# A change to a kernel

A Trainium2 kernel in raw Bass. Each change is traced through the code before it is run; then its result is given, and at the end why.

## The kernel

This version passes the check below. Parts that the changes do not touch are left out, as marked.

~~~python
import concourse.bass as bass
from concourse import mybir
TOKENS, D, KP, S, R, E, HID = 1024, 256, 768, 64, 512, 4, 1024
SEQ = 16
P = 128
G = TOKENS // P
HT = TOKENS // 2
DC, KC, RC, HC = D // P, KP // P, R // P, HID // P
TOPK = 2
NT = (TOPK * TOKENS + E * (P - 1)) // P
NTP = NT + 1
EPS = 1e-5
C_IDENT, C_IOTA, C_TRI, C_ONES = 0, 128, 256, 384
# ... lines 14 to 17 left out
C_PAD = C_TOK1 + G
C_ORDER = C_PAD + 1
C_RESET = C_ORDER + E * 2 * E
C_NEGHALF = C_RESET + E * G
C_COLS = C_NEGHALF + G
V_B1, V_GB, V_LD, V_RB1, V_RW2 = 0, DC, 2 * DC, 3 * DC, 3 * DC + RC
V_COLS = V_RW2 + RC * E
def tower(nc, xT, w1, w2, b2, bw, cw, gw, rw1, rb2, we1, be1, we2, be2, vecs, consts, out):
# ... lines 26 to 28 left out
    AX = mybir.AxisListType
    BASE = 16512
    KB = 1024
    def place(name, shape, at, dt=f32):
        return nc.alloc_sbuf_tensor_at(name, [P] + shape, dt, offset=BASE + int(at * KB))
    w1e_hi = place("w1e_hi", [E, DC, HID], 0, f32r)
    w1e_raw = place("w1e_raw", [E, DC, HID], 32)
    w1e_lo = place("w1e_lo", [E, DC, HID], 32, f32r)
    w2e_hi = place("w2e_hi", [E, HC, D], 64, f32r)
    w2e_raw = place("w2e_raw", [E, HC, D], 96)
    w2e_lo = place("w2e_lo", [E, HC, D], 96, f32r)
    x_hi = place("x_hi", [KC, TOKENS], 64, f32r)
    w1_hi = place("w1_hi", [KC, D], 88, f32r)
    x_raw = place("x_raw", [KC, TOKENS], 96)
# ... lines 43 to 58 stand in the diff
    cst = place("cst", [C_COLS], 149)
    vec = place("vec", [V_COLS], 151.75)
    rb2_bc = place("rb2_bc", [E], 151.875)
    decay = place("decay", [DC], 151.90625)
# ... lines 63 to 71 left out
    rw1_hi = place("rw1_hi", [DC, R], 152.75, f32r)
    rw1_raw = place("rw1_raw", [DC, R], 156.75)
    rw1_lo = place("rw1_lo", [DC, R], 156.75, f32r)
    gw_hi = place("gw_hi", [DC, D], 160.75, f32r)
    gw_raw = place("gw_raw", [DC, D], 162.75)
    gw_lo = place("gw_lo", [DC, D], 162.75, f32r)
    w2_hi = place("w2_hi", [DC, D], 164.75, f32r)
    w2_raw = place("w2_raw", [DC, D], 166.75)
    w2_lo = place("w2_lo", [DC, D], 166.75, f32r)
    cw_hi = place("cw_hi", [D], 168.75, f32r)
    cw_raw = place("cw_raw", [D], 169.75)
    cw_lo = place("cw_lo", [D], 169.75, f32r)
    bw_st = place("bw_st", [DC, 2 * S], 170.75, f32r)
    bw_raw = place("bw_raw", [DC, S], 206.75)
    h = place("h", [G, D], 171.75)
    xn = place("xn", [G, D], 179.75)
    h1_hi = place("h1_hi", [DC, TOKENS], 187.75, f32r)
    h1_raw = place("h1_raw", [DC, TOKENS], 195.75)
# ... lines 90 to 109 stand in the diff
    tstart = place("tstart", [E], RT + 2.0625)
    reach = place("reach", [NTP, E - 1], RT + 2.125)
    e_f = place("e_f", [NTP], RT + 2.375)
# ... lines 113 to 118 left out
    hi2 = place("hi2", [2 * G], RT + 3.25)
    lo2 = place("lo2", [2 * G], RT + 3.3125)
    vals = place("vals", [2 * G, 3], RT + 3.375)
# ... lines 122 to 130 stand in the diff
    xg_lo = place("xg_lo", [2, DC, P], 177.75, f32r)
    hpre = place("hpre", [2, HID], 179.75)
    hT_hi = place("hT_hi", [2, HC, P], 187.75, f32r)
    hT_raw = place("hT_raw", [2, HC, P], 195.75)
    hT_lo = place("hT_lo", [2, HC, P], 195.75, f32r)
    xg = place("xg", [2, D], 203.75)
    xn_rows = nc.dram_tensor("xn_rows", [TOKENS, D], f32, kind="Internal").ap()
# ... lines 138 to 145 stand in the diff
    wsm_hi_ok, wsm_ok = sem("wsm_hi_ok"), sem("wsm_ok")
    w1e_hi_ok, w1e_ok = sem("w1e_hi_ok"), sem("w1e_ok")
    w2e_hi_ok, w2e_ok = sem("w2e_hi_ok"), sem("w2e_ok")
# ... lines 149 to 155 stand in the diff
    c_done, attn_ok, attnT_done, h2_ok = sem("c_done"), sem("attn_ok"), sem("attnT_done"), sem("h2_ok")
    router_done, rh_hi_ok, rh_ok = sem("router_done"), sem("rh_hi_ok"), sem("rh_ok")
    rh_used, logitsT_ok, logits_done, rw2_ok = sem("rh_used"), sem("logitsT_ok"), sem("logits_done"), sem("rw2_ok")
    shifted_ok, exp_ok, mask_ok, counts_done = sem("shifted_ok"), sem("exp_ok"), sem("mask_ok"), sem("counts_done")
    onehot_ok, table_done, emap_ok, idx_ok = sem("onehot_ok"), sem("table_done"), sem("emap_ok"), sem("idx_ok")
    xn_stored, h2_stored, zero_ok = sem("xn_stored"), sem("h2_stored"), sem("zero_ok")
# ... lines 162 to 165 left out
    y_ok, yw_ok, scattered = sem("y_ok"), sem("yw_ok"), sem("scattered")
    dve_step = sem("dve_step")
    ident = cst[:, C_IDENT:C_IDENT + P]
    def half(k):
        return slice(k * HT, (k + 1) * HT)
    def rows(g):
# ... lines 172 to 187 stand in the diff
            sp.dma_start(gw_raw[:, :, :], gw.rearrange("(c p) n -> p c n", p=P)).then_inc(mid_in, 16)
            sp.dma_start(rw1_raw[:, :, :], rw1.rearrange("(c p) n -> p c n", p=P)).then_inc(mid_in, 16)
            sp.dma_start(rb2_bc[:, :], rb2.partition_broadcast(P)).then_inc(mid_in, 16)
            for e in range(E):
                sp.dma_start(w1e_raw[:, e], we1[e].rearrange("(c p) n -> p c n", p=P)).then_inc(w1e_in[e], 16)
            sp.dma_start(be2_bc[:, :, :], be2.partition_broadcast(P)).then_inc(be_in, 16)
            sp.wait_ge(embed_done, 2 * DC)
            for e in range(E):
                sp.dma_start(w2e_raw[:, e], we2[e].rearrange("(c p) n -> p c n", p=P)).then_inc(w2e_in[e], 16)
            sp.wait_ge(zero_ok, 1)
            sp.dma_start(out[TOKENS:TOKENS + P, :], zero[:, :]).then_inc(h2_stored, 16)
            for k in range(2):
                gs = slice(4 * k, 4 * k + 4)
                sp.wait_ge(h2_ok, 4 * (k + 1))
                sp.dma_start(out[half(k), :].rearrange("(g p) n -> p g n", p=P), h[:, gs, :]).then_inc(h2_stored, 16)
                sp.wait_ge(xn_v_ok, 4 + 2 * (k + 1))
                sp.wait_ge(xn_a_ok, 4 + 2 * (k + 1))
                sp.dma_start(xn_rows[half(k), :].rearrange("(g p) n -> p g n", p=P), xn[:, gs, :]).then_inc(xn_stored, 16)
            sp.wait_ge(rh_used, 2 * RC)
# ... lines 207 to 213 stand in the diff
                nc.gpsimd.tensor_tensor(rstd[:, 4 * k:4 * k + 4], veps[:, 4 * k:4 * k + 4],
# ... lines 215 to 231 stand in the diff
                w2e_low(e)
            pool.wait_ge(idx_ok, 1)
# ... lines 234 to 258 left out
        @block.scalar
        def _(act):
# ... lines 261 to 293 stand in the diff
                    nc.scalar.activation(xn[:, g, :], h[:, g, :], ACT.Identity, bias=shift[:, g:g + 1],
                                         scale=rstd[:, g:g + 1]).then_inc(xn_a_ok, 1)
            def xT_high(n):
# ... lines 297 to 349 stand in the diff
            def gelu(j, par, first):
                for n in range(2):
# ... lines 352 to 386 left out
        def _(dve):
            steps = [0]
            V = nc.vector
            def then(ins):
                steps[0] += 1
                ins.then_inc(dve_step, 1)
# ... lines 393 to 416 stand in the diff
                for g in gs:
                    last = V.bn_stats(stats[:, g, :], h[:, g, :])
                then(last)
                for g in gs:
                    last = V.bn_aggr(mv[:, g, :], stats[:, g, :])
                then(last)
                V.tensor_scalar(veps[:, 4 * k:4 * k + 4], mv[:, 4 * k:4 * k + 4, 1], EPS, None,
                                ALU.add).then_inc(veps_ok, 1)
                dve.wait_ge(rstd_ok, n + 1)
                V.scalar_tensor_tensor(shift[:, 4 * k:4 * k + 4], mv[:, 4 * k:4 * k + 4, 0], -1.0,
                                       rstd[:, 4 * k:4 * k + 4], ALU.mult, ALU.mult).then_inc(shift_ok, 1)
                for g in gs[0:2]:
                    V.tensor_scalar(xn[:, g, :], h[:, g, :], mv[:, g, 0:1], rstd[:, g:g + 1], ALU.subtract,
                                    ALU.mult).then_inc(xn_v_ok, 1)
            def xT_low(n):
                k = n % 2
# ... lines 433 to 483 stand in the diff
                return steps[0]
            def up(ap, n):
                return ap.unsqueeze(2).broadcast_to([P, ap.shape[1], n])
            def lead(ap, n):
                return ap.unsqueeze(1).broadcast_to([P, n, ap.shape[1]])
# ... lines 489 to 512 stand in the diff
            then(V.tensor_reduce(lsum[:, :], ex[:, :, :], AX.X, ALU.add))
            then(V.reciprocal(lrec[:, :], lsum[:, :]))
            V.tensor_tensor(pr[:, :, :], ex[:, :, :], up(lrec[:, :], E), ALU.mult)
# ... lines 516 to 548 left out
            V.tensor_tensor(oh_hi[:, :, :], up(hi2[:, :], NTP), lead(cst[:, C_IOTA20:C_IOTA20 + NTP], 2 * G),
                            ALU.is_equal)
            for a in range(2):
                V.tensor_copy(vals[:, a * G:(a + 1) * G, 0], cst[:, C_TOK1:C_TOK1 + G])
# ... lines 553 to 570 stand in the diff
            V.tensor_copy(e_of_tile[:, :], e_f[:, :]).then_inc(emap_ok, 1)
            dve.wait_ge(table_done, 1)
            then(V.tensor_copy(tab[:, :, :], bank[0][:, 0:3 * NTP].rearrange("p (k j) -> p k j", k=3)))
            V.tensor_scalar(gather_idx[:, :], tab[:, 0, :], -1.0, 0.0, ALU.add, ALU.max).then_inc(idx_ok, 1)
# ... lines 575 to 626 left out
        def _(pe):
            T = nc.tensor
            def three(dst, st_hi, st_lo, mv_hi, mv_lo, first, last):
# ... lines 630 to 656 stand in the diff
                    for g in range(4 * k, 4 * k + 4):
                        if g % 4 < 2:
                            pe.wait_ge(xn_v_ok, 2 * n + g % 4 + 1)
                        else:
# ... lines 661 to 746 stand in the diff
                    pe.wait_ge(xg_ok, j)
                for c in range(DC):
                    ins = T.transpose(bank[3][:, c * P:(c + 1) * P], xg[:, par, c * P:(c + 1) * P], ident)
                ins.then_inc(xgT_done, 1)
# ... lines 751 to 772 left out
            def down_proj(j, par, first):
# ... lines 774 to 776 left out
                for hc in range(HC):
# ... lines 778 to 781 left out
                    ins = three(bank[par][:, 0:D], hT_hi[:, par, hc, :], hT_lo[:, par, hc, :], w_hi, w_lo,
                                hc == 0, hc == HC - 1)
# ... lines 784 to 797 stand in the diff
                for par in range(2):
                    i = 2 * m + par
# ... lines 800 to 816 left out
    xT = a["x"].reshape(64, 3, gh, 16, gh, 16).transpose(1, 3, 5, 0, 2, 4).reshape(KC, P, TOKENS)
# ... lines 818 to 824 left out
    consts = np.concatenate([
        np.eye(P), one * (p + 1), p[:, None] < p[None, :], np.ones((P, P)), one * (P * np.arange(1, NT + 1)),
        one * np.arange(NTP), one * (P * np.arange(G)), p[:, None] + P * np.arange(G) + 1, p[:, None] + TOKENS + 1,
        one * np.stack([e[None, :] > e[:, None], e[None, :] < e[:, None]], axis=1).reshape(1, -1),
        one * (np.arange(E * G) % G != 0), np.full((P, G), -0.5)], axis=1).astype(np.float32)
# ... lines 830 to 842 left out
~~~

## The check

Each version is built for the chip and then run in the instruction-level simulator with its race detector on. The run must end, and the outputs must be finite and agree with the reference within bounds. A version can fail by a data race, a semaphore race, a deadlock, NaN or inf, wrong values, a read of memory that it has not written, or a refusal by the build. The simulator fills memory that was never written with NaN and refuses most reads of bytes that still belong to an earlier tile. The race detector takes semaphore waits and drains, with what follows from them, as order. Queue order serves between TensorE's matmuls and transposes, except in the row-tile case below; on another engine it does not order a compute instruction's write after an earlier compute instruction's read, whatever the distance. It also counts as data races, when nothing orders them, two engines on one PSUM bank and 32-partition quadrant, reads included; two matmuls from different row tiles of one tiling mode into one bank and quadrant; and two Pool instructions in which different Q7 cores both read or both write the same 16 partitions, the cores being counted from each operand's start partition. A wait on an engine's compute instruction covers its earlier compute instructions. Most reads of SBUF or PSUM bytes last written under another tensor's name are refused, padding included.

## Change 1, to the kernel above

~~~diff
--- before.py
+++ after.py
@@ -43,16 +43,17 @@
     x_lo = place("x_lo", [KC, TOKENS], 96, f32r)
     w1_raw = place("w1_raw", [KC, D], 120)
     w1_lo = place("w1_lo", [KC, D], 120, f32r)
-    scan_out = place("scan_out", [DC, TOKENS], 64)
-    bu_hi = place("bu_hi", [TOKENS], 80, f32r)
-    bu_lo = place("bu_lo", [TOKENS], 84, f32r)
+    bu_hi = place("bu_hi", [TOKENS], 72, f32r)
+    bu_lo = place("bu_lo", [TOKENS], 76, f32r)
+    scan_out = place("scan_out", [DC, TOKENS], 80)
     gate = place("gate", [DC, TOKENS], 88)
+    carry = place("carry", [HT], 126)
+    powers = place("powers", [DC, SEQ], 207.25)
     rh_hi = place("rh_hi", [4, HT], 128, f32r)
     rh_raw = place("rh_raw", [4, HT], 136)
     rh_lo = place("rh_lo", [4, HT], 136, f32r)
     rw2_st = place("rw2_st", [RC, P], 203.75, f32r)
     logitsT = place("logitsT", [TOKENS], 164.75)
-    warm = place("warm", [P + HT], 179.75, mybir.dt.bfloat16)
     be1_bc = place("be1_bc", [E, HID], 128)
     be2_bc = place("be2_bc", [E, D], 144)
     b2_bc = place("b2_bc", [D], 148)
@@ -90,20 +91,20 @@
     h1_lo = place("h1_lo", [DC, TOKENS], 195.75, f32r)
     xT_hi = place("xT_hi", [DC, TOKENS], 187.75, f32r)
     xT_lo = place("xT_lo", [DC, TOKENS], 195.75, f32r)
-    carry = place("carry", [HT], 64 + 8)
-    powers = place("powers", [DC, SEQ], 64 + 10)
     zero = place("zero", [D], 205.75)
+    unused = place("unused", [1], 207.5)
+    CH = 168.75
+    lg = place("lg", [G, E], CH)
+    lmax = place("lmax", [G], CH + .125)
+    lsum = place("lsum", [G], CH + .15625)
+    lrec = place("lrec", [G], CH + .1875)
+    ex = place("ex", [G, E], CH + .25)
+    pr = place("pr", [G, E], CH + .375)
+    beats = place("beats", [G, E, 2, E], CH + .5)
+    rank = place("rank", [G, E], CH + 1.5)
+    mask = place("mask", [E, G], CH + 1.625)
+    incl = place("incl", [E, G], CH + 1.75)
     RT = 152.75
-    lg = place("lg", [G, E], RT)
-    lmax = place("lmax", [G], RT + .125)
-    lsum = place("lsum", [G], RT + .15625)
-    lrec = place("lrec", [G], RT + .1875)
-    ex = place("ex", [G, E], RT + .25)
-    pr = place("pr", [G, E], RT + .375)
-    beats = place("beats", [G, E, 2, E], RT + .5)
-    rank = place("rank", [G, E], RT + 1.5)
-    mask = place("mask", [E, G], RT + 1.625)
-    incl = place("incl", [E, G], RT + 1.75)
     full = place("full", [E, G], RT + 1.875)
     ntile = place("ntile", [E], RT + 2)
     base = place("base", [E], RT + 2.03125)
@@ -122,9 +123,9 @@
     thr_ge = place("thr_ge", [2 * G, NT], RT + 3.75)
     oh_hi = place("oh_hi", [2 * G, NTP], RT + 5)
     tab_rhs = place("tab_rhs", [2 * G, 3, NTP], RT + 6.25, f32r)
-    oh_lo = place("oh_lo", [2 * G, P], RT + 10, f32r)
-    tab = place("tab", [3, NTP], RT + 18)
-    padz = place("padz", [NTP], RT + 18.25)
+    oh_lo = place("oh_lo", [2 * G, P], 187.75, f32r)
+    tab = place("tab", [3, NTP], RT + 10)
+    padz = place("padz", [NTP], RT + 10.25)
     y = place("y", [2, D], 171.75)
     y_w = place("y_w", [2, D], 173.75)
     xg_hi = place("xg_hi", [2, DC, P], 175.75, f32r)
@@ -138,8 +139,8 @@
     bank = [nc.alloc_psum_tensor(f"bank{i}", [P, 512], f32) for i in range(8)]
     def sem(name):
         return nc.alloc_semaphore(name)
-    x_in = [sem(f"x_in{k}") for k in range(KC)]
-    vec_in, small_in, mid_in, be_in = sem("vec_in"), sem("small_in"), sem("mid_in"), sem("be_in")
+    x_in = [sem(f"x_in{n}") for n in range(2 * KC)]
+    vec_in, w2_in, cst_in, mid_in, be_in = sem("vec_in"), sem("w2_in"), sem("cst_in"), sem("mid_in"), sem("be_in")
     w1e_in = [sem(f"w1e_in{e}") for e in range(E)]
     w2e_in = [sem(f"w2e_in{e}") for e in range(E)]
     x_hi_ok, x_ok = sem("x_hi_ok"), sem("x_ok")
@@ -149,7 +150,7 @@
     embed_done, silu_done, h1_ok = sem("embed_done"), sem("silu_done"), sem("h1_ok")
     tok_done, h_ok = sem("tok_done"), sem("h_ok")
     veps_ok, rstd_ok, shift_ok = sem("veps_ok"), sem("rstd_ok"), sem("shift_ok")
-    xn_v_ok, xn_a_ok, warm_ok = sem("xn_v_ok"), sem("xn_a_ok"), sem("warm_ok")
+    xn_v_ok, xn_a_ok, rw1_ok = sem("xn_v_ok"), sem("xn_a_ok"), sem("rw1_ok")
     xnT_done, xT_hi_ok, xT_ok = sem("xnT_done"), sem("xT_hi_ok"), sem("xT_ok")
     bu_done, bu_hi_ok, bu_ok = sem("bu_done"), sem("bu_hi_ok"), sem("bu_ok")
     gate_done, gate_ok, decay_ok = sem("gate_done"), sem("gate_ok"), sem("decay_ok")
@@ -172,16 +173,19 @@
         return slice(g * P, (g + 1) * P)
     def bf(ap):
         return ap.bitcast(f32)
+    RB = (4, 5, 1)
     FULL = range(4, 18)
     with nc.Block() as block:
         @block.sync
         def _(sp):
             for k in range(KC):
-                sp.dma_start(x_raw[:, k, :], xT[k, :, :]).then_inc(x_in[k], 16)
+                sp.dma_start(x_raw[:, k, half(0)], xT[k, :, half(0)]).then_inc(x_in[k], 16)
                 sp.dma_start(w1_raw[:, k, :], w1[k * P:(k + 1) * P, :]).then_inc(x_in[k], 16)
-            sp.dma_start(w2_raw[:, :, :], w2.rearrange("(c p) n -> p c n", p=P)).then_inc(small_in, 16)
-            sp.dma_start(b2_bc[:, :], b2.partition_broadcast(P)).then_inc(small_in, 16)
-            sp.dma_start(cst[:, :], consts[:, :]).then_inc(small_in, 16)
+            sp.dma_start(w2_raw[:, :, :], w2.rearrange("(c p) n -> p c n", p=P)).then_inc(w2_in, 16)
+            for k in range(KC):
+                sp.dma_start(x_raw[:, k, half(1)], xT[k, :, half(1)]).then_inc(x_in[KC + k], 16)
+            sp.dma_start(b2_bc[:, :], b2.partition_broadcast(P)).then_inc(cst_in, 16)
+            sp.dma_start(cst[:, :], consts[:, :]).then_inc(cst_in, 16)
             sp.dma_start(bw_raw[:, :, :], bw.rearrange("(c p) n -> p c n", p=P)).then_inc(mid_in, 16)
             sp.dma_start(cw_raw[0:S, :], cw[:, :]).then_inc(mid_in, 16)
             sp.dma_start(cw_raw[S:2 * S, :], cw[:, :]).then_inc(mid_in, 16)
@@ -207,7 +211,6 @@
             sp.dma_start(be1_bc[:, :, :], be1.partition_broadcast(P)).then_inc(be_in, 16)
         @block.gpsimd
         def _(pool):
-            nc.gpsimd.memset(zero[:, :], 0.0).then_inc(zero_ok, 1)
             def inverse_deviation(n):
                 k = n % 2
                 pool.wait_ge(veps_ok, n + 1)
@@ -215,17 +218,23 @@
                                         cst[:, C_NEGHALF:C_NEGHALF + 4], ALU.pow).then_inc(rstd_ok, 1)
             def w1e_low(e):
                 pool.wait_ge(w1e_hi_ok, e + 1)
-                nc.gpsimd.tensor_tensor(w1e_lo[:, e], w1e_raw[:, e], bf(w1e_hi[:, e]), ALU.subtract).then_inc(w1e_ok, 1)
+                for c in range(DC):
+                    nc.gpsimd.tensor_tensor(w1e_lo[:, e, c], w1e_raw[:, e, c], bf(w1e_hi[:, e, c]),
+                                            ALU.subtract).then_inc(w1e_ok, 1)
             def w2e_low(e):
-                pool.wait_ge(w2e_hi_ok, e + 1)
-                nc.gpsimd.tensor_tensor(w2e_lo[:, e], w2e_raw[:, e], bf(w2e_hi[:, e]), ALU.subtract).then_inc(w2e_ok, 1)
-            pool.wait_ge(small_in, 48)
+                for s in (slice(0, 4), slice(4, 8)):
+                    pool.wait_ge(w2e_hi_ok, 2 * e + s.start // 4 + 1)
+                    nc.gpsimd.tensor_tensor(w2e_lo[:, e, s], w2e_raw[:, e, s], bf(w2e_hi[:, e, s]),
+                                            ALU.subtract).then_inc(w2e_ok, 1)
+            pool.wait_ge(cst_in, 32)
             inverse_deviation(0)
+            pool.wait_ge(wsm_hi_ok, 6)
+            nc.gpsimd.tensor_tensor(rw1_lo[:, :, :], rw1_raw[:, :, :], bf(rw1_hi[:, :, :]), ALU.subtract).then_inc(rw1_ok, 1)
             inverse_deviation(1)
             w1e_low(0)
             w1e_low(1)
+            inverse_deviation(2)
             w1e_low(2)
-            inverse_deviation(2)
             inverse_deviation(3)
             w1e_low(3)
             for e in range(E):
@@ -261,33 +270,27 @@
             def hi_part(dst, src, done):
                 nc.scalar.activation(dst, src, ACT.Copy).then_inc(done, 1)
             act.dma_start(vec[:, :], vecs[:, :]).then_inc(vec_in, 16)
-            for k in range(KC):
-                act.wait_ge(x_in[k], 32)
-                nc.scalar.activation(w1_hi[:, k, :], w1_raw[:, k, :], ACT.Copy)
-                hi_part(x_hi[:, k, :], x_raw[:, k, :], x_hi_ok)
-            act.wait_ge(small_in, 48)
-            hi_part(w2_hi[:, :, :], w2_raw[:, :, :], wsm_hi_ok)
-            act.wait_ge(vec_in, 16)
-            for k in range(2):
-                for oc in range(DC):
-                    act.wait_ge(embed_done, k * DC + oc + 1)
-                    b = bank[k * DC + oc]
-                    nc.scalar.activation(h1_raw[:, oc, half(k)], b[:, :], ACT.Silu, bias=vec[:, V_B1 + oc:V_B1 + oc + 1])
-                    nc.scalar.activation(h1_hi[:, oc, half(k)], b[:, :], ACT.Silu,
-                                         bias=vec[:, V_B1 + oc:V_B1 + oc + 1]).then_inc(silu_done, 1)
-            act.wait_ge(mid_in, 96)
-            hi_part(bw_st[:, :, 0:S], bw_raw[:, :, :], wsm_hi_ok)
-            hi_part(gw_hi[:, :, :], gw_raw[:, :, :], wsm_hi_ok)
-            hi_part(cw_hi[:, :], cw_raw[:, :], wsm_hi_ok)
-            act.wait_ge(rw2_ok, 1)
-            hi_part(rw2_st[:, :, 0:E], vec[:, V_RW2:V_RW2 + RC * E].rearrange("p (c e) -> p c e", e=E), wsm_hi_ok)
-            nc.scalar.activation(decay[:, :], vec[:, V_LD:V_LD + DC], ACT.Sigmoid).then_inc(decay_ok, 1)
+            def table(fn):
+                nc.scalar.activation(unused[:, :], vec[:, 0:1], fn)
+            def x_high(hf, k):
+                n = hf * KC + k
+                act.wait_ge(x_in[n], 32 if hf == 0 else 16)
+                if hf == 0:
+                    nc.scalar.activation(w1_hi[:, k, :], w1_raw[:, k, :], ACT.Copy)
+                hi_part(x_hi[:, k, half(hf)], x_raw[:, k, half(hf)], x_hi_ok)
+            def silu(k, oc):
+                act.wait_ge(embed_done, k * DC + oc + 1)
+                b = bank[k * DC + oc]
+                nc.scalar.activation(h1_raw[:, oc, half(k)], b[:, :], ACT.Silu, bias=vec[:, V_B1 + oc:V_B1 + oc + 1])
+                nc.scalar.activation(h1_hi[:, oc, half(k)], b[:, :], ACT.Silu,
+                                     bias=vec[:, V_B1 + oc:V_B1 + oc + 1]).then_inc(silu_done, 1)
             def w1e_high(e):
                 act.wait_ge(w1e_in[e], 16)
                 hi_part(w1e_hi[:, e], w1e_raw[:, e], w1e_hi_ok)
             def w2e_high(e):
                 act.wait_ge(w2e_in[e], 16)
-                hi_part(w2e_hi[:, e], w2e_raw[:, e], w2e_hi_ok)
+                for s in (slice(0, 4), slice(4, 8)):
+                    hi_part(w2e_hi[:, e, s], w2e_raw[:, e, s], w2e_hi_ok)
             def normalise(n):
                 act.wait_ge(shift_ok, n + 1)
                 for g in range(4 * (n % 2) + 2, 4 * (n % 2) + 4):
@@ -297,53 +300,86 @@
                 for c in range(DC):
                     act.wait_ge(xnT_done, n * DC + c + 1)
                     hi_part(xT_hi[:, c, half(n % 2)], bank[(n % 2) * DC + c][:, :], xT_hi_ok)
-            w1e_high(0)
-            w1e_high(1)
-            normalise(0)
-            normalise(1)
-            xT_high(0)
-            w1e_high(2)
-            xT_high(1)
             def bu_high(k):
                 act.wait_ge(bu_done, k + 1)
-                hi_part(bu_hi[:, half(k)], bank[4 + k][:, :], bu_hi_ok)
+                hi_part(bu_hi[:, half(k)], bank[2 * k][:, :], bu_hi_ok)
             def gates(k, oc):
                 act.wait_ge(gate_done, k * DC + oc + 1)
-                nc.scalar.activation(gate[:, oc, half(k)], bank[6 + oc][:, :], ACT.Sigmoid,
+                nc.scalar.activation(gate[:, oc, half(k)], bank[4 + 2 * k + oc][:, :], ACT.Sigmoid,
                                      bias=vec[:, V_GB + oc:V_GB + oc + 1]).then_inc(gate_ok, 1)
-            bu_high(0)
-            bu_high(1)
-            gates(0, 0)
-            gates(0, 1)
-            gates(1, 0)
-            gates(1, 1)
-            w1e_high(3)
-            hi_part(rw1_hi[:, :, :], rw1_raw[:, :, :], wsm_hi_ok)
-            act.wait_ge(attn_ok, 2 * DC)
-            w2e_high(0)
-            normalise(2)
-            w2e_high(1)
-            normalise(3)
-            xT_high(2)
-            w2e_high(2)
-            xT_high(3)
-            for n in range(2 * RC):
+            def router(n):
                 rc = n % RC
                 act.wait_ge(router_done, n + 1)
                 if n >= 4:
                     act.wait_ge(rh_used, n - 3)
                 for dst in (rh_raw, rh_hi):
-                    ins = nc.scalar.activation(dst[:, n % 4, :], bank[4 + n % 4][:, :], ACT.Gelu,
+                    ins = nc.scalar.activation(dst[:, n % 4, :], bank[RB[n % 3]][:, :], ACT.Gelu,
                                                bias=vec[:, V_RB1 + rc:V_RB1 + rc + 1])
                 ins.then_inc(rh_hi_ok, 1)
-                if n % RC == 1 and n > RC:
-                    act.wait_ge(rh_used, RC)
-                    nc.scalar.activation(logitsT[0:2 * E, half(0)], bank[0][0:2 * E, :], ACT.Copy).then_inc(logitsT_ok, 1)
+            act.wait_ge(vec_in, 16)
+            nc.scalar.activation(decay[:, :], vec[:, V_LD:V_LD + DC], ACT.Sigmoid).then_inc(decay_ok, 1)
+            for k in range(KC):
+                x_high(0, k)
+            table(ACT.Silu)
+            x_high(1, 0)
+            act.wait_ge(w2_in, 16)
+            hi_part(w2_hi[:, :, :], w2_raw[:, :, :], wsm_hi_ok)
+            x_high(1, 1)
+            x_high(1, 2)
+            x_high(1, 3)
+            silu(0, 0)
+            silu(0, 1)
+            x_high(1, 4)
+            x_high(1, 5)
+            act.wait_ge(mid_in, 96)
+            hi_part(bw_st[:, :, 0:S], bw_raw[:, :, :], wsm_hi_ok)
+            hi_part(gw_hi[:, :, :], gw_raw[:, :, :], wsm_hi_ok)
+            hi_part(cw_hi[:, :], cw_raw[:, :], wsm_hi_ok)
+            act.wait_ge(rw2_ok, 1)
+            hi_part(rw2_st[:, :, 0:E], vec[:, V_RW2:V_RW2 + RC * E].rearrange("p (c e) -> p c e", e=E), wsm_hi_ok)
+            hi_part(rw1_hi[:, :, :], rw1_raw[:, :, :], wsm_hi_ok)
+            silu(1, 0)
+            normalise(0)
+            silu(1, 1)
+            xT_high(0)
+            table(ACT.Sigmoid)
+            bu_high(0)
+            gates(0, 0)
+            gates(0, 1)
+            w1e_high(0)
+            normalise(1)
+            w1e_high(1)
+            xT_high(1)
+            bu_high(1)
+            gates(1, 0)
+            gates(1, 1)
+            table(ACT.Gelu)
+            w1e_high(2)
+            normalise(2)
+            w1e_high(3)
+            xT_high(2)
+            w2e_high(0)
+            router(0)
+            router(1)
+            normalise(3)
+            router(2)
+            xT_high(3)
+            router(3)
+            w2e_high(1)
+            router(4)
+            act.wait_ge(attn_ok, 2 * DC)
+            w2e_high(2)
+            router(5)
+            act.wait_ge(rh_used, RC)
+            nc.scalar.activation(logitsT[0:2 * E, half(0)], bank[0][0:2 * E, :], ACT.Copy).then_inc(logitsT_ok, 1)
+            router(6)
+            router(7)
             act.wait_ge(rh_used, 2 * RC)
-            nc.scalar.activation(logitsT[0:2 * E, half(1)], bank[1][0:2 * E, :], ACT.Copy).then_inc(logitsT_ok, 1)
-            act.wait_ge(shifted_ok, 1)
+            nc.scalar.activation(logitsT[0:2 * E, half(1)], bank[2][0:2 * E, :], ACT.Copy).then_inc(logitsT_ok, 1)
+            act.wait_ge(shifted_ok, 2)
             nc.scalar.activation(ex[:, :, :], lg[:, :, :], ACT.Exp).then_inc(exp_ok, 1)
             w2e_high(3)
+            table(ACT.Gelu)
             def xg_high(j, par):
                 act.wait_ge(xgT_done, j + 1)
                 hi_part(xg_hi[:, par], bank[3][:, 0:D].rearrange("p (c t) -> p c t", c=DC), xg_hi_ok)
@@ -393,24 +429,20 @@
                 dve.wait_ge(dve_step, steps[0])
             def lo_part(dst, src, hi, done):
                 V.tensor_tensor(dst, src, bf(hi), ALU.subtract).then_inc(done, 1)
-            V.memset(warm[:, :], 0.0).then_inc(warm_ok, 1)
+            V.memset(zero[:, :], 0.0).then_inc(zero_ok, 1)
+            then(V.memset(carry[:, :], 1.0))
+            V.memset(carry[:, :].rearrange("p (b t) -> p b t", t=SEQ)[:, :, 0:1], 0.0)
             V.memset(bf(rw2_st[:, :, :]), 0.0).then_inc(rw2_ok, 1)
-            for k in range(KC):
-                dve.wait_ge(x_hi_ok, k + 1)
-                V.tensor_tensor(w1_lo[:, k, :], w1_raw[:, k, :], bf(w1_hi[:, k, :]), ALU.subtract)
-                lo_part(x_lo[:, k, :], x_raw[:, k, :], x_hi[:, k, :], x_ok)
-            dve.wait_ge(wsm_hi_ok, 1)
-            lo_part(w2_lo[:, :, :], w2_raw[:, :, :], w2_hi[:, :, :], wsm_ok)
-            for k in range(2):
+            then(V.memset(powers[:, :, :], 1.0))
+            def x_low(hf, k):
+                dve.wait_ge(x_hi_ok, hf * KC + k + 1)
+                if hf == 0:
+                    V.tensor_tensor(w1_lo[:, k, :], w1_raw[:, k, :], bf(w1_hi[:, k, :]), ALU.subtract)
+                lo_part(x_lo[:, k, half(hf)], x_raw[:, k, half(hf)], x_hi[:, k, half(hf)], x_ok)
+            def h1_low(k):
                 for oc in range(DC):
                     dve.wait_ge(silu_done, k * DC + oc + 1)
                     lo_part(h1_lo[:, oc, half(k)], h1_raw[:, oc, half(k)], h1_hi[:, oc, half(k)], h1_ok)
-            dve.wait_ge(wsm_hi_ok, 5)
-            lo_part(rw2_st[:, :, E:2 * E], vec[:, V_RW2:V_RW2 + RC * E].rearrange("p (c e) -> p c e", e=E),
-                    rw2_st[:, :, 0:E], wsm_ok)
-            lo_part(bw_st[:, :, S:2 * S], bw_raw[:, :, :], bw_st[:, :, 0:S], wsm_ok)
-            lo_part(gw_lo[:, :, :], gw_raw[:, :, :], gw_hi[:, :, :], wsm_ok)
-            lo_part(cw_lo[:, :], cw_raw[:, :], cw_hi[:, :], wsm_ok)
             def normalise(n):
                 k = n % 2
                 gs = range(4 * k, 4 * k + 4)
@@ -433,51 +465,81 @@
                 for c in range(DC):
                     dve.wait_ge(xT_hi_ok, n * DC + c + 1)
                     lo_part(xT_lo[:, c, half(k)], bank[k * DC + c][:, :], xT_hi[:, c, half(k)], xT_ok)
-            for k in range(2):
+            def embedded(k):
                 for g in range(4 * k, 4 * k + 4):
                     dve.wait_ge(tok_done, g + 1)
-                    ins = V.tensor_tensor(h[:, g, :], bank[4 + g % 4][:, 0:D], b2_bc[:, :], ALU.add)
-                    ins.then_inc(h_ok, 1)
+                    V.tensor_tensor(h[:, g, :], bank[4 + g % 4][:, 0:D], b2_bc[:, :], ALU.add).then_inc(h_ok, 1)
                 dve.wait_ge(h_ok, 4 * (k + 1))
-                normalise(k)
-            for k in range(2):
-                xT_low(k)
-            then(V.memset(carry[:, :], 1.0))
-            V.memset(carry[:, :].rearrange("p (b t) -> p b t", t=SEQ)[:, :, 0:1], 0.0)
-            then(V.memset(powers[:, :, :], 1.0))
+            def bu_low(k):
+                dve.wait_ge(bu_hi_ok, k + 1)
+                lo_part(bu_lo[:, half(k)], bank[2 * k][:, :], bu_hi[:, half(k)], bu_ok)
+            def attend(k, oc):
+                n = k * DC + oc
+                dve.wait_ge(c_done, n + 1)
+                gv = gate[:, oc, half(k)].rearrange("p (b t) -> p b t", t=SEQ)
+                sv = scan_out[:, oc, half(k)].rearrange("p (b t) -> p b t", t=SEQ)
+                then(V.tensor_tensor(sv, bank[2 * k + 1 - oc][:, :].rearrange("p (b t) -> p b t", t=SEQ),
+                                     powers[:, oc, :].unsqueeze(1).broadcast_to([P, HT // SEQ, SEQ]), ALU.mult))
+                then(V.tensor_tensor_scan(scan_out[:, oc, half(k)], carry[:, :], scan_out[:, oc, half(k)], 0.0,
+                                          ALU.mult, ALU.add))
+                dve.wait_ge(gate_ok, n + 1)
+                V.tensor_tensor(gv[:, :, 1:SEQ], gv[:, :, 1:SEQ], sv[:, :, 0:SEQ - 1], ALU.mult)
+                V.memset(gv[:, :, 0:1], 0.0).then_inc(attn_ok, 1)
+            def residual(k):
+                for g in range(4 * k, 4 * k + 4):
+                    dve.wait_ge(attnT_done, g + 1)
+                    V.tensor_tensor(h[:, g, :], bank[4 + g // 2][:, (g % 2) * D:(g % 2 + 1) * D], h[:, g, :],
+                                    ALU.add).then_inc(h2_ok, 1)
+                dve.wait_ge(h2_ok, 4 * (k + 1))
+            def rh_low(n):
+                dve.wait_ge(rh_hi_ok, n + 1)
+                lo_part(rh_lo[:, n % 4, :], rh_raw[:, n % 4, :], rh_hi[:, n % 4, :], rh_ok)
+            for k in range(KC):
+                x_low(0, k)
             dve.wait_ge(decay_ok, 1)
             for c in range(DC):
-                last = V.tensor_tensor_scan(powers[:, c, 1:SEQ], decay[:, c:c + 1].broadcast_to([P, SEQ - 1]),
-                                            carry[:, 0:1].broadcast_to([P, SEQ - 1]), 1.0, ALU.mult, ALU.add)
-            then(last)
-            for k in range(2):
-                dve.wait_ge(bu_hi_ok, k + 1)
-                lo_part(bu_lo[:, half(k)], bank[4 + k][:, :], bu_hi[:, half(k)], bu_ok)
-                for oc in range(DC):
-                    n = k * DC + oc
-                    dve.wait_ge(c_done, n + 1)
-                    gv = gate[:, oc, half(k)].rearrange("p (b t) -> p b t", t=SEQ)
-                    sv = scan_out[:, oc, half(k)].rearrange("p (b t) -> p b t", t=SEQ)
-                    then(V.tensor_tensor(sv, bank[n][:, :].rearrange("p (b t) -> p b t", t=SEQ),
-                                         powers[:, oc, :].unsqueeze(1).broadcast_to([P, HT // SEQ, SEQ]), ALU.mult))
-                    then(V.tensor_tensor_scan(scan_out[:, oc, half(k)], carry[:, :], scan_out[:, oc, half(k)], 0.0,
-                                              ALU.mult, ALU.add))
-                    dve.wait_ge(gate_ok, n + 1)
-                    V.tensor_tensor(gv[:, :, 1:SEQ], gv[:, :, 1:SEQ], sv[:, :, 0:SEQ - 1], ALU.mult)
-                    V.memset(gv[:, :, 0:1], 0.0).then_inc(attn_ok, 1)
-            dve.wait_ge(wsm_hi_ok, 6)
-            lo_part(rw1_lo[:, :, :], rw1_raw[:, :, :], rw1_hi[:, :, :], wsm_ok)
-            for k in range(2):
-                for g in range(4 * k, 4 * k + 4):
-                    dve.wait_ge(attnT_done, g + 1)
-                    V.tensor_tensor(h[:, g, :], bank[4 + g % 4][:, 0:D], h[:, g, :], ALU.add).then_inc(h2_ok, 1)
-                dve.wait_ge(h2_ok, 4 * (k + 1))
-                normalise(2 + k)
-            for k in range(2):
-                xT_low(2 + k)
-            for n in range(2 * RC):
-                dve.wait_ge(rh_hi_ok, n + 1)
-                lo_part(rh_lo[:, n % 4, :], rh_raw[:, n % 4, :], rh_hi[:, n % 4, :], rh_ok)
+                V.tensor_tensor_scan(powers[:, c, 1:SEQ], decay[:, c:c + 1].broadcast_to([P, SEQ - 1]),
+                                     carry[:, 1:2].broadcast_to([P, SEQ - 1]), 1.0, ALU.mult, ALU.mult)
+            x_low(1, 0)
+            dve.wait_ge(wsm_hi_ok, 1)
+            lo_part(w2_lo[:, :, :], w2_raw[:, :, :], w2_hi[:, :, :], wsm_ok)
+            x_low(1, 1)
+            x_low(1, 2)
+            x_low(1, 3)
+            h1_low(0)
+            x_low(1, 4)
+            x_low(1, 5)
+            dve.wait_ge(cst_in, 32)
+            embedded(0)
+            normalise(0)
+            dve.wait_ge(wsm_hi_ok, 5)
+            lo_part(rw2_st[:, :, E:2 * E], vec[:, V_RW2:V_RW2 + RC * E].rearrange("p (c e) -> p c e", e=E),
+                    rw2_st[:, :, 0:E], wsm_ok)
+            lo_part(bw_st[:, :, S:2 * S], bw_raw[:, :, :], bw_st[:, :, 0:S], wsm_ok)
+            lo_part(gw_lo[:, :, :], gw_raw[:, :, :], gw_hi[:, :, :], wsm_ok)
+            lo_part(cw_lo[:, :], cw_raw[:, :], cw_hi[:, :], wsm_ok)
+            h1_low(1)
+            xT_low(0)
+            embedded(1)
+            bu_low(0)
+            normalise(1)
+            attend(0, 0)
+            attend(0, 1)
+            xT_low(1)
+            bu_low(1)
+            residual(0)
+            normalise(2)
+            attend(1, 0)
+            xT_low(2)
+            attend(1, 1)
+            rh_low(0)
+            residual(1)
+            rh_low(1)
+            normalise(3)
+            rh_low(2)
+            xT_low(3)
+            for n in range(3, 2 * RC):
+                rh_low(n)
             def mark(ins):
                 steps[0] += 1
                 ins.then_inc(dve_step, 1)
@@ -489,24 +551,29 @@
             def ge(ap):
                 return ap.rearrange("p e g -> p g e")
             flat = lambda t: t[:, :, :].rearrange("p e g -> p (e g)")
-            dve.wait_ge(logits_done, 2)
-            parts = bank[2][:, 0:G * 2 * E].rearrange("p (g e) -> p g e", e=2 * E)
-            then(V.tensor_tensor(lg[:, :, :], parts[:, :, 0:E], lead(rb2_bc[:, :], G), ALU.add))
-            then(V.tensor_tensor(lg[:, :, :], parts[:, :, E:2 * E], lg[:, :, :], ALU.add))
-            pj = lg[:, :, :].unsqueeze(2).broadcast_to([P, G, E, E])
-            pe_ = lg[:, :, :].unsqueeze(3).broadcast_to([P, G, E, E])
-            V.tensor_tensor(beats[:, :, :, 0, :], pj, pe_, ALU.is_gt)
-            compared = mark(V.tensor_tensor(beats[:, :, :, 1, :], pj, pe_, ALU.is_ge))
-            topped = mark(V.tensor_reduce(lmax[:, :], lg[:, :, :], AX.X, ALU.max))
-            dve.wait_ge(dve_step, compared)
-            b4 = beats[:, :, :, :, :].rearrange("p g e k j -> p g (e k j)")
-            masked = mark(V.tensor_tensor(b4, b4, lead(cst[:, C_ORDER:C_ORDER + 2 * E * E], G), ALU.mult))
-            dve.wait_ge(dve_step, topped)
-            V.tensor_tensor(lg[:, :, :], lg[:, :, :], up(lmax[:, :], E), ALU.subtract).then_inc(shifted_ok, 1)
-            dve.wait_ge(dve_step, masked)
-            then(V.tensor_reduce(rank[:, :, :], beats[:, :, :, :, :].rearrange("p g e k j -> p g e (k j)"), AX.X,
-                                 ALU.add))
-            then(V.tensor_scalar(ge(mask[:, :, :]), rank[:, :, :], TOPK - 0.5, None, ALU.is_lt))
+            def choose(k):
+                s = slice(4 * k, 4 * k + 4)
+                n = 4
+                dve.wait_ge(logits_done, k + 1)
+                parts = bank[6][:, 0:G * 2 * E].rearrange("p (g e) -> p g e", e=2 * E)[:, s]
+                then(V.tensor_tensor(lg[:, s, :], parts[:, :, 0:E], lead(rb2_bc[:, :], n), ALU.add))
+                then(V.tensor_tensor(lg[:, s, :], parts[:, :, E:2 * E], lg[:, s, :], ALU.add))
+                pj = lg[:, s, :].unsqueeze(2).broadcast_to([P, n, E, E])
+                pe_ = lg[:, s, :].unsqueeze(3).broadcast_to([P, n, E, E])
+                V.tensor_tensor(beats[:, s, :, 0, :], pj, pe_, ALU.is_gt)
+                compared = mark(V.tensor_tensor(beats[:, s, :, 1, :], pj, pe_, ALU.is_ge))
+                topped = mark(V.tensor_reduce(lmax[:, s], lg[:, s, :], AX.X, ALU.max))
+                dve.wait_ge(dve_step, compared)
+                b4 = beats[:, s, :, :, :].rearrange("p g e k j -> p g (e k j)")
+                masked = mark(V.tensor_tensor(b4, b4, lead(cst[:, C_ORDER:C_ORDER + 2 * E * E], n), ALU.mult))
+                dve.wait_ge(dve_step, topped)
+                V.tensor_tensor(lg[:, s, :], lg[:, s, :], up(lmax[:, s], E), ALU.subtract).then_inc(shifted_ok, 1)
+                dve.wait_ge(dve_step, masked)
+                then(V.tensor_reduce(rank[:, s, :], beats[:, s, :, :, :].rearrange("p g e k j -> p g e (k j)"), AX.X,
+                                     ALU.add))
+                then(V.tensor_scalar(ge(mask[:, :, s]), rank[:, s, :], TOPK - 0.5, None, ALU.is_lt))
+            choose(0)
+            choose(1)
             V.tensor_tensor_scan(flat(incl), cst[:, C_RESET:C_RESET + E * G], flat(mask), 0.0, ALU.mult,
                                  ALU.add).then_inc(mask_ok, 1)
             dve.wait_ge(exp_ok, 1)
@@ -553,18 +620,18 @@
             dve.wait_ge(dve_step, w_ready)
             w_high = mark(V.tensor_copy(vals[:, :, 1].bitcast(f32r), w2f))
             dve.wait_ge(dve_step, laned)
-            for a in range(2):
-                s = slice(a * G, (a + 1) * G)
-                if a == 0:
-                    V.tensor_tensor(oh_lo[:, s, :], lead(cst[:, C_IOTA:C_IOTA + P], G), up(lo2[:, s], P), ALU.is_equal)
+            iota = cst[:, C_IOTA:C_IOTA + P]
+            for q in range(4):
+                s = slice(q * G // 2, (q + 1) * G // 2)
+                lanes = V.tensor_tensor(oh_lo[:, s, :], lead(iota, G // 2), up(lo2[:, s], P), ALU.is_equal)
+                if q == 0:
                     dve.wait_ge(dve_step, w_high)
                     then(V.tensor_tensor(vals[:, :, 2], w2f, vals[:, :, 1], ALU.subtract))
-                    V.tensor_tensor(tab_rhs[:, :, :, :], oh_hi[:, :, :].unsqueeze(2).broadcast_to([P, 2 * G, 3, NTP]),
-                                    vals[:, :, :].unsqueeze(3).broadcast_to([P, 2 * G, 3, NTP]),
-                                    ALU.mult).then_inc(onehot_ok, 1)
-                else:
-                    V.tensor_tensor(oh_lo[:, s, :], lead(cst[:, C_IOTA:C_IOTA + P], G), up(lo2[:, s], P),
-                                    ALU.is_equal).then_inc(onehot_ok, 1)
+                if q % 2 == 0:
+                    t = slice(q * G // 2, (q + 2) * G // 2)
+                    lanes = V.tensor_tensor(tab_rhs[:, t, :, :], oh_hi[:, t, :].unsqueeze(2).broadcast_to([P, G, 3, NTP]),
+                                            vals[:, t, :].unsqueeze(3).broadcast_to([P, G, 3, NTP]), ALU.mult)
+                lanes.then_inc(onehot_ok, 1)
             then(V.tensor_tensor(reach[:, :, :], up(cst[:, C_IOTA20:C_IOTA20 + NTP], E - 1),
                                  lead(tstart[:, 1:E], NTP), ALU.is_ge))
             then(V.tensor_reduce(e_f[:, :], reach[:, :, :], AX.X, ALU.add))
@@ -630,27 +697,33 @@
                 T.matmul(dst, st_hi, mv_hi, start=first, stop=False)
                 T.matmul(dst, st_hi, mv_lo, start=False, stop=False)
                 return T.matmul(dst, st_lo, mv_hi, start=False, stop=last)
-            pe.wait_ge(warm_ok, 1)
-            for _ in range(14):
-                T.matmul(bank[7][:, :], warm[:, 0:P], warm[:, P:P + HT], start=True, stop=True)
-            for k in range(KC):
-                pe.wait_ge(x_ok, k + 1)
-                for hf in range(2):
-                    for oc in range(DC):
-                        o = slice(oc * P, (oc + 1) * P)
-                        ins = three(bank[hf * DC + oc][:, :], w1_hi[:, k, o], w1_lo[:, k, o],
-                                    x_hi[:, k, half(hf)], x_lo[:, k, half(hf)], k == 0, k == KC - 1)
-                        if k == KC - 1:
-                            ins.then_inc(embed_done, 1)
-            pe.wait_ge(wsm_ok, 1)
-            for g in range(G):
-                pe.wait_ge(h1_ok, DC * (g // 4 + 1))
-                if g >= 4:
-                    pe.wait_ge(h_ok, g - 3)
-                for c in range(DC):
-                    ins = three(bank[4 + g % 4][:, 0:D], h1_hi[:, c, rows(g)], h1_lo[:, c, rows(g)],
-                                w2_hi[:, c, :], w2_lo[:, c, :], c == 0, c == DC - 1)
-                ins.then_inc(tok_done, 1)
+            def keep_warm(count):
+                z = zero[:, :].bitcast(mybir.dt.bfloat16)
+                for _ in range(count):
+                    T.matmul(bank[7][:, :], z[:, 0:P], z, start=True, stop=True)
+            def embed(hf, k):
+                x = slice(hf * HT, (hf + 1) * HT)
+                pe.wait_ge(x_hi_ok, hf * KC + k + 1)
+                for oc in range(DC):
+                    T.matmul(bank[hf * DC + oc][:, :], w1_hi[:, k, oc * P:(oc + 1) * P], x_hi[:, k, x], start=k == 0,
+                             stop=False)
+                pe.wait_ge(x_ok, hf * KC + k + 1)
+                for oc in range(DC):
+                    o = slice(oc * P, (oc + 1) * P)
+                    T.matmul(bank[hf * DC + oc][:, :], w1_hi[:, k, o], x_lo[:, k, x], start=False, stop=False)
+                    ins = T.matmul(bank[hf * DC + oc][:, :], w1_lo[:, k, o], x_hi[:, k, x], start=False,
+                                   stop=k == KC - 1)
+                    if k == KC - 1:
+                        ins.then_inc(embed_done, 1)
+            def second_layer(k):
+                for g in range(4 * k, 4 * k + 4):
+                    pe.wait_ge(h1_ok, DC * (k + 1))
+                    if g >= 4:
+                        pe.wait_ge(h_ok, g - 3)
+                    for c in range(DC):
+                        ins = three(bank[4 + g % 4][:, 0:D], h1_hi[:, c, rows(g)], h1_lo[:, c, rows(g)],
+                                    w2_hi[:, c, :], w2_lo[:, c, :], c == 0, c == DC - 1)
+                    ins.then_inc(tok_done, 1)
             def transpose_xn(n):
                 k = n % 2
                 for c in range(DC):
@@ -661,86 +734,113 @@
                             pe.wait_ge(xn_a_ok, 2 * n + g % 4 - 1)
                         ins = T.transpose(bank[k * DC + c][:, rows(g % 4)], xn[:, g, c * P:(c + 1) * P], ident)
                     ins.then_inc(xnT_done, 1)
-            transpose_xn(0)
-            transpose_xn(1)
-            pe.wait_ge(wsm_ok, 5)
             def b_proj(k):
                 pe.wait_ge(xT_ok, DC * (k + 1))
-                pe.wait_ge(h_ok, G)
-                dst = bank[4 + k][:, :]
+                dst = bank[2 * k][:, :]
                 for c in range(DC):
                     T.matmul(dst, bw_st[:, c, :], xT_hi[:, c, half(k)], start=c == 0, stop=False)
                     ins = T.matmul(dst, bw_st[:, c, :], xT_lo[:, c, half(k)], start=False, stop=c == DC - 1)
                 ins.then_inc(bu_done, 1)
             def gate_proj(k, oc):
                 o = slice(oc * P, (oc + 1) * P)
-                if k == 1:
-                    pe.wait_ge(gate_ok, oc + 1)
+                pe.wait_ge(h_ok, 5 + 2 * k + oc)
                 for c in range(DC):
-                    ins = three(bank[6 + oc][:, :], gw_hi[:, c, o], gw_lo[:, c, o],
+                    ins = three(bank[4 + 2 * k + oc][:, :], gw_hi[:, c, o], gw_lo[:, c, o],
                                 xT_hi[:, c, half(k)], xT_lo[:, c, half(k)], c == 0, c == DC - 1)
                 ins.then_inc(gate_done, 1)
             def c_proj(k):
                 pe.wait_ge(bu_ok, k + 1)
                 for oc in range(DC):
                     o = slice(oc * P, (oc + 1) * P)
-                    three(bank[k * DC + oc][:, :], cw_hi[:, o], cw_lo[:, o], bu_hi[:, half(k)], bu_lo[:, half(k)],
+                    three(bank[2 * k + 1 - oc][:, :], cw_hi[:, o], cw_lo[:, o], bu_hi[:, half(k)], bu_lo[:, half(k)],
                           True, True).then_inc(c_done, 1)
-            b_proj(0)
-            b_proj(1)
-            gate_proj(0, 0)
-            c_proj(0)
-            gate_proj(0, 1)
-            c_proj(1)
-            gate_proj(1, 0)
-            gate_proj(1, 1)
-            pe.wait_ge(gate_ok, 2 * DC)
-            for g in range(G):
-                pe.wait_ge(attn_ok, DC * (g // 4 + 1))
-                if g >= 4:
-                    pe.wait_ge(h2_ok, g - 3)
-                for c in range(DC):
-                    ins = T.transpose(bank[4 + g % 4][:, c * P:(c + 1) * P], gate[:, c, rows(g)], ident)
-                ins.then_inc(attnT_done, 1)
-            transpose_xn(2)
-            transpose_xn(3)
-            pe.wait_ge(wsm_ok, 6)
+            def turn_back(k):
+                pe.wait_ge(attn_ok, DC * (k + 1))
+                for g in range(4 * k, 4 * k + 4):
+                    for c in range(DC):
+                        ins = T.transpose(bank[4 + g // 2][:, (g % 2) * D + c * P:(g % 2) * D + (c + 1) * P],
+                                          gate[:, c, rows(g)], ident)
+                    ins.then_inc(attnT_done, 1)
             def logits(n):
                 k, rc = divmod(n, RC)
                 pe.wait_ge(rh_ok, n + 1)
-                T.matmul(bank[k][:, :], rw2_st[:, rc, :], rh_hi[:, n % 4, :], start=rc == 0, stop=False)
-                T.matmul(bank[k][:, :], rw2_st[:, rc, :], rh_lo[:, n % 4, :], start=False,
+                T.matmul(bank[2 * k][:, :], rw2_st[:, rc, :], rh_hi[:, n % 4, :], start=rc == 0, stop=False)
+                T.matmul(bank[2 * k][:, :], rw2_st[:, rc, :], rh_lo[:, n % 4, :], start=False,
                          stop=rc == RC - 1).then_inc(rh_used, 1)
-            for n in range(2 * RC):
+            def router(n):
                 k, rc = divmod(n, RC)
                 pe.wait_ge(xT_ok, 2 * DC + DC * (k + 1))
-                pe.wait_ge(h2_ok, G)
-                if n >= 4:
-                    pe.wait_ge(rh_hi_ok, n - 3)
+                if n >= 3:
+                    pe.wait_ge(rh_hi_ok, n - 2)
                 o = slice(rc * P, (rc + 1) * P)
                 for c in range(DC):
-                    ins = three(bank[4 + n % 4][:, :], rw1_hi[:, c, o], rw1_lo[:, c, o],
+                    ins = three(bank[RB[n % 3]][:, :], rw1_hi[:, c, o], rw1_lo[:, c, o],
                                 xT_hi[:, c, half(k)], xT_lo[:, c, half(k)], c == 0, c == DC - 1)
                 ins.then_inc(router_done, 1)
-                if n >= 2:
-                    logits(n - 2)
-            logits(2 * RC - 2)
-            logits(2 * RC - 1)
-            for k in range(2):
+            def turn_logits(k):
                 pe.wait_ge(logitsT_ok, k + 1)
+                pe.wait_ge(h2_ok, G)
                 for g in range(4 * k, 4 * k + 4):
-                    ins = T.transpose(bank[2][:, g * 2 * E:(g + 1) * 2 * E], logitsT[0:2 * E, rows(g)],
+                    ins = T.transpose(bank[6][:, g * 2 * E:(g + 1) * 2 * E], logitsT[0:2 * E, rows(g)],
                                       cst[0:2 * E, C_IDENT:C_IDENT + 2 * E])
                 ins.then_inc(logits_done, 1)
+            pe.wait_ge(zero_ok, 1)
+            keep_warm(10)
+            for k in range(KC):
+                embed(0, k)
+            for k in range(3):
+                embed(1, k)
+            pe.wait_ge(wsm_ok, 1)
+            second_layer(0)
+            for k in range(3, KC):
+                embed(1, k)
+            pe.wait_ge(cst_in, 32)
+            transpose_xn(0)
+            second_layer(1)
+            pe.wait_ge(wsm_ok, 5)
+            b_proj(0)
+            gate_proj(0, 0)
+            gate_proj(0, 1)
+            c_proj(0)
+            transpose_xn(1)
+            b_proj(1)
+            gate_proj(1, 0)
+            turn_back(0)
+            gate_proj(1, 1)
+            c_proj(1)
+            transpose_xn(2)
+            pe.wait_ge(rw1_ok, 1)
+            router(0)
+            router(1)
+            turn_back(1)
+            router(2)
+            logits(0)
+            router(3)
+            logits(1)
+            transpose_xn(3)
+            logits(2)
+            router(4)
+            logits(3)
+            router(5)
+            logits(4)
+            router(6)
+            turn_logits(0)
+            logits(5)
+            router(7)
+            logits(6)
+            logits(7)
+            turn_logits(1)
             pe.wait_ge(mask_ok, 1)
             T.matmul(bank[3][:, 0:E], cst[:, C_TRI:C_TRI + P], incl[:, :, G - 1], start=True, stop=True)
             T.matmul(bank[3][:, E:2 * E], cst[:, C_ONES:C_ONES + P], incl[:, :, G - 1], start=True,
                      stop=True).then_inc(counts_done, 1)
+            keep_warm(24)
             for a in range(2 * G):
-                pe.wait_ge(onehot_ok, a // G + 1)
+                pe.wait_ge(onehot_ok, 2 * a // G + 1)
                 ins = T.matmul(bank[0][:, 0:3 * NTP], oh_lo[:, a, :],
                                tab_rhs[:, a].rearrange("p k j -> p (k j)"), start=a == 0, stop=a == 2 * G - 1)
             ins.then_inc(table_done, 1)
+            keep_warm(10)
             def turn_in(j, par, count):
                 pe.wait_ge(gathered[par], 16 * count)
                 if not isinstance(j, int) or j >= 1:
@@ -784,14 +884,14 @@
                 ins.then_inc(down_done, 1)
             pe.wait_ge(emap_ok, 1)
             turn_in(0, 0, 1)
-            pe.wait_ge(w1e_ok, E)
+            pe.wait_ge(w1e_ok, DC * E)
             for i in range(4):
                 up_proj(i, i % 2, i == 0)
                 turn_in(i + 1, (i + 1) % 2, (i + 1) // 2 + 1)
                 if i >= 1:
                     turn(i - 1, (i - 1) % 2, i - 1 == 0)
                 if i == 2:
-                    pe.wait_ge(w2e_ok, E)
+                    pe.wait_ge(w2e_ok, 2 * E)
                 if i >= 2:
                     down_proj(i - 2, i % 2, i - 2 < 2)
             with pe.Fori(FULL.start // 2, FULL.stop // 2) as m:
~~~

### Trace

1. Hunks in order.
- Placement: `bu_hi`, `bu_lo`, `scan_out`, `carry`, `powers` move; `warm` is dropped.
- Routing scratch moves to `CH`, `oh_lo` and `tab` move, `unused` is new.
- `x_in` becomes 12 semaphores; `small_in` splits into `w2_in` and `cst_in`; `rw1_ok` is new.
- SP loads x by halves.
- Pool: rw1 low part added, w1e and w2e lows split.
- ACT, DVE and PE streams are reordered into half-token pieces, and PSUM banks are reassigned (`RB`, bu in 0/2, c in `2*k+1-oc`, gates in 4 to 7, logits in 0/2, turned logits in 6).
- `choose(k)` halves the routing comparisons; `onehot_ok` counts to 4; the final waits become `DC * E` and `2 * E`.

2. Small placements. `bw_raw` is 2*64*4 = 512 B, 206.75 to 207.25. `powers` is 2*16*4 = 128 B, to 207.375. `unused` starts at 207.5. `zero` holds 205.75 to 206.75. These are disjoint.

3. Constants. Is `carry` complete before use? `then(V.memset(carry..., 1.0))` waits, then the zero columns are set, and the later `then(V.memset(powers...))` covers that. The powers scan multiplies by decay and by `carry[:, 1:2]`, which is 1.0, from initial 1.0: decay, decay^2, and so on, as intended. Its input waits on `decay_ok`. `zero` is written under its own name before `zero_ok`, and PE waits for that before `keep_warm(10)`. Its bf16 view has 512 columns, so one bank is filled.

4. Who else uses the bytes of `carry`? It has 512*4 = 2 KiB at 126, so 126 to 128. `w1_raw` ends at 126, but `w2e_raw` has 4*8*256*4 = 32 KiB at 96, so expert 3 occupies 120 to 128. The SP code is `sp.wait_ge(embed_done, 2 * DC)`, then `sp.dma_start(w2e_raw[:, e], ...)` for e = 0..3. The fourth `embed_done` comes from PE's `embed(1, 5)`. The later reads are in `attend`: `V.tensor_tensor_scan(scan_out..., carry[:, :], ...)`. `attend(0, 0)` waits for `c_done` 1, and `c_proj(0)` comes after `embed(1, 5)` on PE. `attend(1, 1)` is later still. SP waits on nothing derived from any `attend` between `embed_done` 4 and the load for e = 3. The transfer may land before, during or after the four scans, so this is an unordered write against a read. If it lands first, the scan multipliers are weights and the bytes are under another name. The old place, 72, lay in `w2e_hi`, whose ACT writes followed `act.wait_ge(attn_ok, 2 * DC)`.

5. The `w2e_hi` writes that now precede that wait. `w2e_high(0)` writes 64 to 72: only old `x_hi`, finished through `embed_done`. `w2e_high(1)` writes 72 to 80, which is `bu_hi` and `bu_lo`. Its last reader is `c_proj(1)`; PE issues `router(0)` afterwards, and ACT has waited `router_done` 1. The Trainium skill's TensorE page states that matmuls complete in program order, so that closes. `w2e_high(2)` covers `scan_out` 80 to 88 after `attn_ok` 4. `w2e_high(3)` covers `gate` after `exp_ok`'s Exp, far behind `turn_back(1)`.

6. First banks. `embed(0, k)` uses 0 and 1; `embed(1, k)` uses 2 and 3. `transpose_xn(0)` into 0 and 1 follows xn, which follows `h_ok`, itself after `h1_low(0)` and both Silu reads. `b_proj(0)` into 0 waits `xT_ok` 2, after ACT and DVE have read 0 and 1. `c_proj(0)` writes bank 1 for oc 0 and bank 0 for oc 1 after `bu_ok` 1; `attend` reads `bank[2*k+1-oc]`, the same map.

7. Gates. `gate_proj(0, 0)` waits `h_ok` 5 for bank 4, then 6, 7 and 8 for banks 5, 6, 7, matching `embedded(1)` with g = 4..7. `turn_back(0)` into banks 4 and 5 waits `attn_ok` 2, which follows `gate_ok` 2. `turn_back(1)` into 6 and 7 waits `attn_ok` 4, which follows `gate_ok` 4.

8. Router ring. Banks 4, 5, 1 for n = 0, 1, 2: `xT_ok` 6 is behind `residual(0)` and the reads of bank 1. At n = 3, bank 4 needs `rh_hi_ok` 1, the Gelu reader's count; n = 7, bank 5, needs 5. The ACT slots of `rh` wait `rh_used` n-3 from n = 4. `logits(4)` first writes bank 2 after `router(4)` has waited `xT_ok` 8, hence after all reads of it.

9. Is there a cycle? PE's `router(0)` and `router(1)` precede `turn_back(1)`; DVE runs `rh_low(0)`, `residual(1)`, `rh_low(1)`; ACT runs both routers before `normalise(3)`. Pool's `inverse_deviation(2)` waits behind `w1e_low(1)`, whose high part precedes `gates(1, 0)`. `inverse_deviation(3)` needs `w1e_high(2)`, also already issued. Everything can advance.

10. Turned logits. `turn_logits(0)` writes bank 6 columns 0 to 31 and gives `logits_done` 1. DVE finishes `rh_low(7)`, then `choose(0)` waits for 1 and reads `bank[6]` in two tensor_tensor instructions. PE's `turn_logits(1)` waits `logitsT_ok` 2 and `h2_ok` 8, then writes `bank[6]` columns 32 to 63. `logitsT_ok` 2 follows `rh_used` 8, which follows `rh_ok` 8, incremented by the DVE instruction before `choose(0)`. Nothing there covers `choose(0)`'s reads, and `choose(0)` has not waited for `logits_done` 2. Disjoint columns do not separate them: the Trainium skill's PSUM page says two engines collide by bank and quadrant whatever the address. The old code waited for `logits_done` 2 first. This is a second unordered pair, TensorE write against VectorE read.

11. Counts. w1e lows give 2*4 = 8 = `DC * E`; w2e lows give 8 = `2 * E`. `onehot_ok`: a = 0 needs 1, but q = 0's increment sits on the product, behind the first `oh_lo`; a = 4 needs 2, a = 8 needs 3, a = 15 needs 4. Each matches its quarter.

12. Weighing. The `carry` overlap and the bank 6 overlap are both missing orders on every schedule. The first is reached earlier and might on some timings surface as a read of foreign bytes, but the absent order is what the detector should name. The forecast is a data race, with no deadlock or build refusal found ahead of it.

Verdict before the run: it fails with a data race (chance of passing: 3 in 100).

### Result

The version failed with a data race.

~~~text
RaceCondition: Single-core race (core 0)
READ(carry_65) without proper synchronization with prior op WRITE(w2e_raw_53) that updates w2e_in3 to 16, but this READ only waited on w2e_in3 >= 0. The prior op is SDMA packets on HWDGE queue of SP (qSPDynamicHW) engines 0,1,2,3,4,5,6,7,8,9,10,11,12,13,14,15 (#35 on engine 0).
Prior Instruction I-190 :  SP DMACopy out=[dt.float32@w2e_raw_53_set+6144:[[8192, 128], [256, 8], [1, 256]]] in=[dt.float32@in_we2_set+786432:[[256, 128], [32768, 8], [1, 256]]] queue=qSPDynamicHW mode=Copy oob_is_err=True cce_op=AluOpType.bypass single_packet=False ant_dge_precooked=True  update:S[w2e_in3]+=16
Current Instruction I-827 : DVE TensorScalarPtr wait:S[dve_step]>=7 out=[dt.float32@scan_out_63_set:[[2048, 128], [1, 512]]] in=[dt.float32@carry_65_set:[[512, 128], [1, 512]], 0, dt.float32@scan_out_63_set:[[2048, 128], [1, 512]]] op0=AluOpType.mult reverse0=False op1=AluOpType.add reverse1=False apply_transpose=False is_tensor_scalar_addr=False is_scalar_tensor_tensor=True is_tensor_tensor_scan=True negate_second_output=False  update:S[dve_step]++1
~~~

## Trying a fix

Step 4 found it: SP's I-190 fills `w2e_raw[:, 3]`, bytes 120 to 128, while DVE's scan I-827 reads `carry` at 126, having waited only for `w2e_in3` 0. `carry` needs bytes without that load. The bank 6 pair of step 10 needs separate banks per half.

~~~diff
--- before.py
+++ after.py
@@ -48,5 +48,5 @@
     scan_out = place("scan_out", [DC, TOKENS], 80)
     gate = place("gate", [DC, TOKENS], 88)
-    carry = place("carry", [HT], 126)
+    carry = place("carry", [HT], 134)
     powers = place("powers", [DC, SEQ], 207.25)
     rh_hi = place("rh_hi", [4, HT], 128, f32r)
@@ -556,5 +556,5 @@
                 n = 4
                 dve.wait_ge(logits_done, k + 1)
-                parts = bank[6][:, 0:G * 2 * E].rearrange("p (g e) -> p g e", e=2 * E)[:, s]
+                parts = bank[6 + k][:, 0:G * 2 * E].rearrange("p (g e) -> p g e", e=2 * E)[:, s]
                 then(V.tensor_tensor(lg[:, s, :], parts[:, :, 0:E], lead(rb2_bc[:, :], n), ALU.add))
                 then(V.tensor_tensor(lg[:, s, :], parts[:, :, E:2 * E], lg[:, s, :], ALU.add))
@@ -782,5 +782,5 @@
                 pe.wait_ge(h2_ok, G)
                 for g in range(4 * k, 4 * k + 4):
-                    ins = T.transpose(bank[6][:, g * 2 * E:(g + 1) * 2 * E], logitsT[0:2 * E, rows(g)],
+                    ins = T.transpose(bank[6 + k][:, g * 2 * E:(g + 1) * 2 * E], logitsT[0:2 * E, rows(g)],
                                       cst[0:2 * E, C_IDENT:C_IDENT + 2 * E])
                 ins.then_inc(logits_done, 1)
~~~

Bytes 134 to 136 are `rh_hi` slot 3. ACT first writes it in `router(3)`, after `shift_ok` 4, which DVE gives after all four scans; `be1_bc` arrives later still. Bank 7 is free after `h2_ok` 8, and `keep_warm(24)` follows `mask_ok`, behind `choose(1)`. Nothing new is waited for, so no cycle arises. The remaining risk is a further fault hidden in the long reordered tail or in a left-out line. Chance of passing: 84 in 100.

The patched version failed with a data race.

~~~text
PsumBankConflict: PSUM bank conflict (core 0): DVE READ(bank4) and the earlier PE WRITE(bank4) both use PSUM bank 4, partitions 0-31, and nothing orders them: the earlier instruction is PE instruction #182 and engine DVE is only synchronized with PE instructions through #180. Two engines may not access one 2048-byte PSUM bank within the same 32-partition quadrant at the same time, reads included and whether or not their bytes overlap (here partitions 0-127 on PE and 0-127 on DVE): the bank is one single-ported RAM per partition and the hardware does not arbitrate. On trn2 the NEFF runs to completion and NRT reports TRAINIUM_NC_ERROR_TYPE_PSUM_COLLISION (NRT_EXEC_COMPLETED_WITH_ERR, code 1004), a colliding read can return corrupted data and a colliding Activation or DVE write is mostly dropped; measured for every pairing of a PE write, an Activation read or write and a DVE read or write in one block, clean across quadrants and across banks. Order the two with a semaphore wait, or put them on different banks. (neuron-cc's scheduler fences such pairs, in a pass concourse does not run; T
~~~

### A second try, on top of the first

The first fault is gone and another that it hid now shows. DVE's read of bank 4 is ordered only after PE instruction #180, while PE #182 writes that bank. The change made `turn_back` write `bank[4 + g // 2]`, so g = 0 and g = 1 share bank 4, two transposes each. `residual` still waits for `attnT_done` g + 1: at g = 0 that is 1, given before g = 1's transposes. The old `bank[4 + g % 4]` kept neighbours apart. Banks 5, 6 and 7 have the same slip at g = 2, 4 and 6. A repair can hold each read until its pair is complete: `(g | 1) + 1` gives 2, 4, 6, 8. Spreading over four banks again would take banks that `gate_proj(1, oc)` uses, so the wait is the place.

~~~diff
--- before.py
+++ after.py
@@ -488,5 +488,5 @@
             def residual(k):
                 for g in range(4 * k, 4 * k + 4):
-                    dve.wait_ge(attnT_done, g + 1)
+                    dve.wait_ge(attnT_done, (g | 1) + 1)
                     V.tensor_tensor(h[:, g, :], bank[4 + g // 2][:, (g % 2) * D:(g % 2 + 1) * D], h[:, g, :],
                                     ALU.add).then_inc(h2_ok, 1)
~~~

Each read now follows all four transposes into its bank; the next pair writes a different bank. `turn_back(k)` issues its four groups after a single wait on `attn_ok`, so counts 2 and 4, then 6 and 8, arrive without anything from `residual(k)`: no cycle. Later writers of banks 4 to 7 follow `xT_ok` 6 or `h2_ok` 8. What remains is a fault further on, in the routing tail or the left-out lines. Chance of passing: 85 in 100.

The patched version passed the check.

The run shows that the three repairs, the new address of `carry`, the separate banks for the turned logits and the later wait in `residual`, together satisfy the check; the patched version was not run on a chip. The patch cures both reported faults and keeps the change. It gives up a small overlap: `residual` reads an even g only after the transposes of g + 1. `bank[6 + k]` went in with the first try, before any run had reported bank 6, so the runs do not prove that it was needed.

## Why change 1 failed

The move of `carry` to 126 set off the first fault. A load is ordered after another engine's compute reader only by a wait derived from that reader, and SP's wait on `embed_done` is met before any `attend` has run. At 72 the bytes lay in `w2e_hi`, which ACT wrote only after `act.wait_ge(attn_ok, 2 * DC)`.

The second fault follows the PSUM rule that two engines need an order on one bank and quadrant, whatever columns they use. A count that rises per g admits a reader while its neighbour's half of the bank is still being written. Before the change, each group within a half had a bank to itself, and `h2_ok` guarded its reuse.

On a chip. Harm comes if the transfer lands before or during a scan: the multipliers become weights. A wait on `w2e_in3` before the scan would order the two but hand the scan weights; at this address the load would have to wait for the scans.

The trace in hindsight. The forecast was right, and step 4 decided it. The result settles step 12's doubt about how the first fault surfaces: as a race. Step 7 is incomplete: it checks how `turn_back` enters its banks, not the reads by `residual`, and so misses the third missing order, which the first try's run reported. That no deadlock was found, as steps 9 and 12 say, agrees with the patched version, whose run ended.

To carry over. When a buffer moves to another address, list every tensor over those bytes and find what orders each write to them, by a load or by an engine, either before the buffer is filled or after its last read. When work is split into halves or packed two tiles to a bank, check that no early signal lets one engine into a bank and quadrant that another engine is still reading or writing.
